# Overflow-column bucket tables built on GpSimd beside the Vector setup, and the initial credit on the bank-read semaphore granted at start-up

A Trainium2 kernel in raw Bass, reviewed for correctness before it was run.

## The reference

~~~python
import numpy as np
import jax
import jax.numpy as jnp
def _softmax(x, axis=-1):
    return jax.nn.softmax(x, axis=axis)
def _gelu(x):
    return jax.nn.gelu(x, approximate=True)
def _silu(x):
    return jax.nn.silu(x)
def _sigmoid(x):
    return jax.nn.sigmoid(x)
def _layernorm(x, axis=-1, eps=1e-05):
    m = jnp.mean(x, axis=axis, keepdims=True)
    v = jnp.var(x, axis=axis, keepdims=True)
    return (x - m) / jnp.sqrt(v + eps)
def _scatter_add(tgt, idx, src, axis=0):
    return tgt.at[idx].add(src)
def _segment_sum(src, seg, n):
    return jax.ops.segment_sum(src, seg, n)
kernel_name = 'mk_gnn_ffn_d1_gnn_r8_20da40'
def setup_inputs(seed: int=0):
    np.random.seed(seed)
    _w = jnp.asarray
    def _rec_inputs():
        import jax
        import jax.numpy as jnp
        _gk = jax.random.key(seed)
        x = -6.415e-05 + 1 * jax.random.normal(jax.random.fold_in(_gk, 1), (1250, 512), jnp.float32)
        src = jax.random.randint(jax.random.fold_in(_gk, 2), (20000,), 0, 1250, jnp.int32)
        dst = jax.random.randint(jax.random.fold_in(_gk, 3), (20000,), 0, 1250, jnp.int32)
        _o = jnp.argsort(dst, stable=True)
        src = src[_o]
        dst = dst[_o]
        edge_weight1 = -0.00598325 + 0.997157 * jax.random.normal(jax.random.fold_in(_gk, 12), (20000, 1), jnp.float32)
        return (x, src, dst, edge_weight1)
    x, src, dst, edge_weight1 = _rec_inputs()
    def _L0_gnn_setup():
        import jax, jax.numpy as jnp
        import numpy as np
        N, D, E, L = (2500, 512, 20000, 4)
        BN_EPS = 1e-05
        def _gine_layer(x, src, dst, edge_attr, eps, We, be, W1, b1, gamma, beta, W2, b2):
            e = edge_attr @ We + be
            m = jax.nn.relu(x[src] + e)
            agg = jax.ops.segment_sum(m, dst, num_segments=x.shape[0])
            h = ((1.0 + eps) * x + agg) @ W1 + b1
            mu = jnp.mean(h, axis=0)
            var = jnp.mean(jnp.square(h - mu), axis=0)
            h = (h - mu) * jax.lax.rsqrt(var + BN_EPS) * gamma + beta
            h = jax.nn.relu(h)
            return jax.nn.relu(h @ W2 + b2)
        key = jax.random.key(seed)
        ks = jax.random.split(key, 10)
        x = jax.random.normal(ks[0], (N, D), dtype=jnp.float32)
        edge_index = jax.random.randint(ks[1], (2, E), 0, N, dtype=jnp.int64)
        edge_attr = jax.random.normal(ks[2], (E, 1), dtype=jnp.float32)
        s1 = 1.0 / np.sqrt(D)
        params = {'eps': jnp.zeros((L,), jnp.float32), 'We': jax.random.normal(ks[3], (L, 1, D), jnp.float32) * 1.0, 'be': jnp.zeros((L, D), jnp.float32), 'W1': jax.random.normal(ks[4], (L, D, D), jnp.float32) * s1, 'b1': jnp.zeros((L, D), jnp.float32), 'gamma': jnp.ones((L, D), jnp.float32), 'beta': jnp.zeros((L, D), jnp.float32), 'W2': jax.random.normal(ks[5], (L, D, D), jnp.float32) * s1, 'b2': jnp.zeros((L, D), jnp.float32)}
        return {'x': x, 'edge_index': edge_index, 'edge_attr': edge_attr, **params}
    _L0_gnn_all = _L0_gnn_setup()
    _L0_gnn_in = {k: v for k, v in _L0_gnn_all.items() if k in ('eps', 'We', 'be', 'W1', 'b1', 'gamma', 'beta', 'W2', 'b2')}
    del _L0_gnn_all
    def _L0_ffn_setup():
        import jax, jax.numpy as jnp
        import numpy as np
        E = 64
        K = 2
        D = 512
        H = 256
        NSH = 2
        ROUTE_SCALE = 2.5
        CAP = 1024
        STD = 0.02
        key = jax.random.key(seed)
        ks = jax.random.split(key, 8)
        x = jax.random.normal(ks[0], (4, 256, D), dtype=jnp.float32)
        gate_w = jax.random.normal(ks[1], (E, D), dtype=jnp.float32) * STD
        w1 = jax.random.normal(ks[2], (E, D, H), dtype=jnp.float32) * STD
        w3 = jax.random.normal(ks[3], (E, D, H), dtype=jnp.float32) * STD
        w2 = jax.random.normal(ks[4], (E, H, D), dtype=jnp.float32) * STD
        sw1 = jax.random.normal(ks[5], (D, H * NSH), dtype=jnp.float32) * STD
        sw3 = jax.random.normal(ks[6], (D, H * NSH), dtype=jnp.float32) * STD
        sw2 = jax.random.normal(ks[7], (H * NSH, D), dtype=jnp.float32) * STD
        return {'x': x, 'gate_w': gate_w, 'w1': w1, 'w3': w3, 'w2': w2, 'sw1': sw1, 'sw3': sw3, 'sw2': sw2}
    _L0_ffn_all = _L0_ffn_setup()
    _L0_ffn_in = {k: v for k, v in _L0_ffn_all.items() if k in ('gate_w', 'w1', 'w3', 'w2', 'sw1', 'sw3', 'sw2')}
    del _L0_ffn_all
    return {'x': x, 'src': src, 'dst': dst, 'edge_weight1': edge_weight1, 'L0_gnn_eps': _L0_gnn_in['eps'], 'L0_gnn_We': _L0_gnn_in['We'], 'L0_gnn_be': _L0_gnn_in['be'], 'L0_gnn_W1': _L0_gnn_in['W1'], 'L0_gnn_b1': _L0_gnn_in['b1'], 'L0_gnn_gamma': _L0_gnn_in['gamma'], 'L0_gnn_beta': _L0_gnn_in['beta'], 'L0_gnn_W2': _L0_gnn_in['W2'], 'L0_gnn_b2': _L0_gnn_in['b2'], 'L0_ffn_gate_w': _L0_ffn_in['gate_w'], 'L0_ffn_w1': _L0_ffn_in['w1'], 'L0_ffn_w3': _L0_ffn_in['w3'], 'L0_ffn_w2': _L0_ffn_in['w2'], 'L0_ffn_sw1': _L0_ffn_in['sw1'], 'L0_ffn_sw3': _L0_ffn_in['sw3'], 'L0_ffn_sw2': _L0_ffn_in['sw2']}
def reference(x, src, dst, edge_weight1, L0_gnn_eps, L0_gnn_We, L0_gnn_be, L0_gnn_W1, L0_gnn_b1, L0_gnn_gamma, L0_gnn_beta, L0_gnn_W2, L0_gnn_b2, L0_ffn_gate_w, L0_ffn_w1, L0_ffn_w3, L0_ffn_w2, L0_ffn_sw1, L0_ffn_sw3, L0_ffn_sw2):
    import jax
    import jax.numpy as jnp
    def _L0_gnn_ref(x, edge_index, edge_attr, eps, We, be, W1, b1, gamma, beta, W2, b2):
        import jax, jax.numpy as jnp
        import numpy as np
        N, D, E, L = (2500, 512, 20000, 4)
        BN_EPS = 1e-05
        def _gine_layer(x, src, dst, edge_attr, eps, We, be, W1, b1, gamma, beta, W2, b2):
            e = edge_attr @ We + be
            m = jax.nn.relu(x[src] + e)
            agg = jax.ops.segment_sum(m, dst, num_segments=x.shape[0])
            h = ((1.0 + eps) * x + agg) @ W1 + b1
            mu = jnp.mean(h, axis=0)
            var = jnp.mean(jnp.square(h - mu), axis=0)
            h = (h - mu) * jax.lax.rsqrt(var + BN_EPS) * gamma + beta
            h = jax.nn.relu(h)
            return jax.nn.relu(h @ W2 + b2)
        src, dst = (edge_index[0], edge_index[1])
        for l in range(L):
            x = _gine_layer(x, src, dst, edge_attr, eps[l], We[l], be[l], W1[l], b1[l], gamma[l], beta[l], W2[l], b2[l])
        return x
    def _L0_ffn_ref(x, gate_w, w1, w3, w2, sw1, sw3, sw2):
        import jax, jax.numpy as jnp
        import numpy as np
        E = 64
        K = 2
        D = 512
        H = 256
        NSH = 2
        ROUTE_SCALE = 2.5
        CAP = 1024
        STD = 0.02
        bs, slen, d = x.shape
        xf = x.reshape(-1, d)
        logits = xf @ gate_w.T
        scores = jax.nn.sigmoid(logits.astype(jnp.float32))
        top_scores, top_idx = jax.lax.top_k(scores, K)
        top_scores = top_scores / (top_scores.sum(-1, keepdims=True) + 1e-20)
        top_scores = top_scores * ROUTE_SCALE
        flat_e = top_idx.reshape(-1)
        x_pairs = jnp.repeat(xf, K, axis=0)
        oh = jax.nn.one_hot(flat_e, E, dtype=jnp.int32)
        pos = jnp.take_along_axis(jnp.cumsum(oh, axis=0), flat_e[:, None], axis=1)[:, 0] - 1
        buf = jnp.zeros((E, CAP, d), dtype=xf.dtype).at[flat_e, pos].set(x_pairs, mode='drop')
        h = jax.nn.silu(jnp.einsum('ecd,edh->ech', buf, w1)) * jnp.einsum('ecd,edh->ech', buf, w3)
        y = jnp.einsum('ech,ehd->ecd', h, w2)
        valid = (pos < CAP)[:, None]
        y_pairs = jnp.where(valid, y[flat_e, jnp.minimum(pos, CAP - 1)], 0.0)
        routed = (y_pairs.reshape(-1, K, d) * top_scores[..., None].astype(xf.dtype)).sum(axis=1)
        shared = jax.nn.silu(xf @ sw1) * (xf @ sw3) @ sw2
        return (shared + routed).reshape(bs, slen, d)
    edge_index = jnp.stack([src, dst])
    x = x + _L0_gnn_ref(_layernorm(x, axis=-1), edge_index, edge_weight1, L0_gnn_eps, L0_gnn_We, L0_gnn_be, L0_gnn_W1, L0_gnn_b1, L0_gnn_gamma, L0_gnn_beta, L0_gnn_W2, L0_gnn_b2)
    x = x + _L0_ffn_ref(_layernorm(x, axis=-1)[None], L0_ffn_gate_w, L0_ffn_w1, L0_ffn_w3, L0_ffn_w2, L0_ffn_sw1, L0_ffn_sw3, L0_ffn_sw2)[0]
    return x
_drawn_inputs = setup_inputs
def setup_inputs(seed=0):
    import zlib
    import numpy as np
    out = dict(_drawn_inputs(seed))
    spreads = {'L0_gnn_eps': (0.0, 0.8),
     'L0_gnn_be': (0.0, 0.1),
     'L0_gnn_b1': (0.0, 0.8),
     'L0_gnn_gamma': (1.0, 0.2),
     'L0_gnn_beta': (0.0, 0.1),
     'L0_gnn_b2': (0.0, 0.1)}
    factors = {}
    for name, (base, spread) in spreads.items():
        noise = np.random.default_rng([zlib.crc32(name.encode()), seed]).standard_normal(out[name].shape)
        drawn = base * np.exp(spread * noise) if base else spread * noise
        out[name] = jnp.asarray(drawn.astype(out[name].dtype))
    for name, factor in factors.items():
        out[name] = (out[name] * factor).astype(out[name].dtype)
    return out
~~~

## The kernel before

This version passed the check below.

Parts that the change does not touch are left out, as marked.

~~~python
import concourse.bass as bass
from concourse import mybir
from contextlib import ExitStack
F32, BF16 = mybir.dt.float32, mybir.dt.bfloat16
I32, U32 = mybir.dt.int32, mybir.dt.uint32
ALU = mybir.AluOpType
ACT = mybir.ActivationFunctionType
AX = mybir.AxisListType
P = 128
N, D, E, L = 1250, 512, 20000, 4
NT = -(-N // P)
NP = NT * P
LAST = N - (NT - 1) * P
KC = D // P
EP = 125
EC = E // EP
BN_EPS = LN_EPS = 1e-5
HB = NT // 2
HALF_MAX = (E - 1) // P + 1 + HB - 1
MAIN = [-(-E * HB * P // N // P) + HB // 2 + 1 + 3, -(-E * (N - HB * P) // N // P) + HB // 2 + 3]
MT = sum(MAIN)
RING = 8
assert MT % RING == 0
PARTS = [0, P, 3 * P, 6 * P, NP]
PRE = 2 * RING
BODY = 2 * KC * RING
assert PRE + BODY <= MAIN[1]
OVER = [HALF_MAX - m for m in MAIN]
OV0 = [MT + RING, MT + RING + OVER[0]]
COLS = MT + RING + sum(OVER)
B_AT = 1024
FULL = -(-E // P)
RROWS = FULL + 1
PADP = 32
PADS = RROWS * P - E
assert PADS % PADP == 0
NX, KX, HX = 64, 2, 256
CAP = 1024
SCALE = 2.5
XOVER = (N * KX - 1) // P
XT = NX + XOVER
XC = HX // P
WR = 4
EARLY = 4
REC = 4
# ... lines 46 to 67 left out
def build(nc, x, src, dst, ew, eps, We, be, W1, b1, gamma, beta, W2, b2,
          gate_w, xw1, xw3, xw2, sw1, sw3, sw2, out, scratch):
    xb_dram, rec_dram, xn_dram, tok_dram, y_dram = scratch
    with ExitStack() as ctx:
        def sb(name, shape, dt=F32):
            return ctx.enter_context(nc.sbuf_tensor(name, shape, dt))
        def sem(name):
            return ctx.enter_context(nc.semaphore(name))
# ... lines 76 to 103 left out
        srcE, ewE, slotF, slotT, slotI, recE, memb, cumu = inside(
            turned, [(EP, (EC,), t) for t in (I32, F32, F32, F32, U32)]
            + [(EP, (EC, REC), F32), (EP, (NT + 1, EC), F32), (EP, (NT, EC), F32)])
        vrow, brow, tmpc, padrec = inside(
            hidden_, [(P, (COLS,), F32)] * 3 + [(PADP, (PADS // PADP, REC), F32)])
        dstE, buckI, buckE = inside(rows, [(EP, (EC + 1,), t) for t in (I32, I32, F32)])
        lg, both, run, pos, slotm, oh0 = inside(
# ... lines 111 to 131 left out
        TS = sb("TS", [P, NT])
        Dd = sb("Dd", [P, NT + 1])
        DD = sb("DD", [P, NT])
        bankI = sb("bankI", [P, COLS], I32)
        NCH = -(-COLS // P)
        rowsel = sb("rowsel", [P, NCH], U32)
# ... lines 138 to 140 left out
        ccol = sb("ccol", [P, NCH, NT])
        idxT = sb("idxT", [P, COLS], U32)
        wT = sb("wT", [P, COLS])
        dloc = sb("dloc", [P, COLS])
        rec4 = sb("rec4", [EP, 4, REC])
        idx4 = sb("idx4", [EP, 4], U32)
# ... lines 147 to 195 left out
        eovI = sb("eovI", [P, XOVER], I32)
        nov = sb("nov", [P, 1], I32)
        shsig = sb("shsig", [P, 2, 320])
        w13 = sb("w13", [P, WR, KC, 2, HX])
        w2e = sb("w2e", [P, WR, XC, D])
        icur = sb("icur", [P, WR], I32)
        xe = ring[:, 0:WR, :]
        ps = ctx.enter_context(nc.psum_tensor("ps", [P, 8, D], F32))
        s_idle = sem("idle")
        s_const = sem("constants")
        s_colid = sem("column_numbers")
        s_zro = sem("zero_bf16")
        s_ldx = sem("x_loaded")
        s_ldd = sem("destinations_loaded")
        s_lde = sem("edges_loaded")
        s_padm = sem("pad_records_made")
        s_rec = sem("records_made")
        s_recw = sem("records_stored")
        s_slot = sem("slots_known")
        s_rot = sem("row_totals_known")
        s_cntp = sem("counts_summed")
        s_uns = sem("order_known")
        s_rsel = sem("row_numbers_ready")
        s_pc = sem("pool_constants")
        s_c4 = sem("pool_copies")
        s_gen = sem("dve_slots_chain")
        s_scat = sem("records_scattered")
        s_rowg = sem("record_rows_gathered")
        s_plane = sem("record_planes_turned")
        s_idx = sem("sources_ready")
        s_tab = sem("tile_tables_ready")
        s_dve = sem("dve_chain")
        s_act = sem("act_chain")
        s_res = sem("residual_added")
        s_ln = sem("layernorm_sums")
        s_lnq = sem("layernorm_roots")
        s_lwe = sem("We_loaded")
        s_lw1 = sem("W1_loaded")
        s_lw2 = sem("W2_b2_loaded")
        s_lbe = sem("be_loaded")
        s_ldv = sem("vectors_loaded")
        s_vt = sem("vectors_turned")
        s_vec = sem("layer_vectors_ready")
        s_sg = sem("staged")
        s_st = sem("x_be_stored")
        s_first = sem("first_indices")
        s_g = [sem(f"gathered{k}") for k in range(RING)]
        s_y = sem("messages_summed")
        s_m = sem("messages_ready")
        s_free = sem("ring_slots_free")
        s_zero = sem("acc_zeroed")
        s_hin = sem("aggregate_read")
        s_tr = sem("bank_filled")
        s_ra = sem("bank_read_by_act")
        s_rd = sem("bank_read_by_dve")
        s_var = sem("bn_variance")
        s_root = sem("bn_root")
        s_bn = sem("bn_ready")
        s_gt = sem("hidden_ready")
        s_xs = sem("x_relu")
        s_og = [sem(f"over_gathered{h}") for h in range(2)]
# ... lines 257 to 312 left out
        def hold(engine, s, value):
            engine.wait_ge(s, value)
            engine.sem_inc(s_idle, 1)
        def halves(l):
            return [(h, sum(MAIN[:h]), MAIN[h] // RING, MAIN[h] % RING) for h in range(2)]
        block = ctx.enter_context(nc.Block())
        @block.sync
        def _(sp):
# ... lines 321 to 349 left out
            with sp.Fori(0, L) as l:
# ... lines 351 to 354 left out
                for t in range(NT):
                    hold(sp, s_sg, l * NT + t + 1)
                    sp.dma_start(xb_dram[t * P:(t + 1) * P, :], hin[:, t, :]).then_inc(s_st, 16)
                hold(sp, s_rd, 10 + l * NT)
                sp.dma_start(w2s[:, :, :], W2[bass.ds(l, 1), :, :].rearrange("o (k p) n -> p (o k) n", p=P)).then_inc(s_lw2, 16)
                sp.dma_start(b2b[:, :], b2[bass.ds(l, 1), :].rearrange("o d -> (o d)").partition_broadcast(P)).then_inc(s_lw2, 16)
# ... lines 361 to 365 left out
            sp.dma_start(xres[0:LAST, NT - 1, :], x[(NT - 1) * P:N, :]).then_inc(s_ldx, 16)
            sp.wait_ge(s_rd, 10 + L * NT)
            sp.dma_start(w1s[:, :, :], sw1.rearrange("(p k) n -> p k n", k=KC)).then_inc(s_swl, 16)
            sp.dma_start(w3s[:, :, :], sw3.rearrange("(p k) n -> p k n", k=KC)).then_inc(s_swl, 16)
# ... lines 370 to 412 left out
            sp.wait_ge(s_out, 16 * NT)
        @block.gpsimd
        def _(pool):
            nc.gpsimd.memset(dstE[:, EC:EC + 1], 1 << 20).then_inc(s_const, 1)
            nc.gpsimd.memset(hin[:, NT - 1, :], 0.0).then_inc(s_const, 1)
            nc.gpsimd.memset(padrec[:, :, :], 0.0).then_inc(s_pc, 1)
            nc.gpsimd.memset(recE[:, :, 3], 0.0).then_inc(s_rec, 1)
            nc.gpsimd.memset(ones[:, :], 1.0).then_inc(s_pc, 1)
            nc.gpsimd.memset(ident[:, :], 0.0).then_inc(s_pc, 1)
            pool.wait_ge(s_pc, 3)
            nc.gpsimd.memset(padrec[:, :, 1], 65536.0).then_inc(s_padm, 1)
            nc.gpsimd.iota(colid[:, :], [[P, NCH]], base=0, channel_multiplier=1,
                           allow_small_or_imprecise_dtypes=True).then_inc(s_colid, 1)
            nc.gpsimd.affine_select(out=below[:, :], in_=ones[:, :], compare_op=ALU.is_gt, fill=0.0, base=0,
                                    pattern=[[1, P]], channel_multiplier=-1).then_inc(s_const, 1)
            nc.gpsimd.affine_select(out=ident[:, :], in_=ident[:, :], compare_op=ALU.not_equal, fill=1.0, base=0,
                                    pattern=[[-1, P]], channel_multiplier=1).then_inc(s_const, 1)
            nc.gpsimd.iota(lane[:, :], [[1, P]], base=0, channel_multiplier=0,
                           allow_small_or_imprecise_dtypes=True).then_inc(s_const, 1)
            for a, n, v in ((0, MAIN[0], 0), (MAIN[0], MAIN[1], B_AT), (MT, RING, 0),
                            (OV0[0], OVER[0], MAIN[0]), (OV0[1], OVER[1], B_AT + MAIN[1])):
                nc.gpsimd.iota(vrow[:, a:a + n], [[1, n]], base=v, channel_multiplier=0,
                               allow_small_or_imprecise_dtypes=True).then_inc(s_const, 1)
            nc.gpsimd.affine_select(out=valid[:, :], in_=ones[:, 0:1], compare_op=ALU.is_gt, fill=0.0, base=LAST,
                                    pattern=[[0, 1]], channel_multiplier=-1).then_inc(s_const, 1)
            nc.gpsimd.iota(tokid[:, :], [[P, NT]], base=0, channel_multiplier=1).then_inc(s_const, 1)
            pool.wait_ge(s_uns, 1)
            pool.wait_ge(s_recw, 32)
            recs = rec_dram.rearrange("r (e c) -> (r e) c", c=REC)
            unsorted = pool.value_load(unsI[0:1, 0:1], min_val=0, max_val=E)
            def scatter(i):
                nc.gpsimd.tensor_copy(rec4[:, :, :], recE[:, bass.ds(i * 4, 4), :]).then_inc(s_c4, 1)
                nc.gpsimd.tensor_copy(idx4[:, :], slotI[:, bass.ds(i * 4, 4)]).then_inc(s_c4, 1)
                hold(pool, s_c4, i * 2 + 2)
                for k in range(4):
                    pool.indirect_dma_start(recs, bass.IndirectOffsetOnAxis(ap=idx4[:, k:k + 1], axis=0),
                                            rec4[:, k, :], None).then_inc(s_scat, 16)
            with pool.If(unsorted > 0):
                pool.wait_ge(s_slot, 1)
                scatter(0)
                with pool.Fori(1, EC // 4) as i:
                    hold(pool, s_scat, 64 * i)
                    scatter(i)
                pool.wait_ge(s_scat, 64 * (EC // 4))
            pool.wait_ge(s_rsel, 1)
            for c in range(NCH):
                n = min(P, COLS - c * P)
                pool.indirect_dma_start(ring[0:n, c, :], None, rec_dram,
                                        bass.IndirectOffsetOnAxis(ap=rowsel[0:n, c:c + 1], axis=0)).then_inc(s_rowg, 16)
            needed = [pool.value_load(flagI[0:1, h:h + 1], min_val=0, max_val=HALF_MAX) for h in range(2)]
            with pool.Fori(0, L) as l:
                hold(pool, s_st, (l + 1) * NT * 16)
                def gather(t, k):
                    hold(pool, s_free, l * MT + t + 1)
                    pool.indirect_dma_start(ring[:, k, :], None, xb_dram,
                                            bass.IndirectOffsetOnAxis(ap=cur[:, k:k + 1], axis=0)).then_inc(s_g[k], 16)
                for h, first, groups, rest in halves(l):
                    with pool.Fori(0, groups) as g:
                        for k in range(RING):
                            gather(first + g * RING + k, (first + k) % RING)
                    for k in range(rest):
                        gather(first + groups * RING + k, (first + k) % RING)
                    with pool.If(needed[h] > MAIN[h]):
                        with pool.Fori(0, OVER[h]) as o:
                            hold(pool, s_ou[h], l * OVER[h] + o + 1)
                            nc.gpsimd.tensor_copy(ovi[:, :], idxT[:, bass.ds(o + OV0[h], 1)]).then_inc(s_oi[h], 1)
                            hold(pool, s_oi[h], l * OVER[h] + o + 1)
                            pool.indirect_dma_start(ovx[:, :], None, xb_dram,
                                                    bass.IndirectOffsetOnAxis(ap=ovi[:, :], axis=0)).then_inc(s_og[h], 16)
            pool.wait_ge(s_const, 12)
            pool.wait_ge(s_ztw, 16)
            pool.wait_ge(s_tabx, 1)
            for k in range(KX):
                for t in range(NT):
                    n = min(P, N - t * P)
                    pool.indirect_dma_start(tok_dram, bass.IndirectOffsetOnAxis(ap=tabx[0:n, k, t:t + 1], axis=0),
                                            tokid[0:n, t:t + 1], None).then_inc(s_scx, 16)
            pool.wait_ge(s_tok, 16)
            pool.wait_ge(s_xnw, 16 * NT)
            def tokens(g, k):
                if not isinstance(g, int):
                    hold(pool, s_tx, (g - 1) * WR + k + 1)
                nc.gpsimd.tensor_copy(icur[:, k:k + 1], tokT[:, bass.ds(g * WR + k, 1)]).then_inc(s_ic, 1)
                hold(pool, s_ic, g * WR + k + 1)
                pool.indirect_dma_start(xe[:, k, :], None, xn_dram,
                                        bass.IndirectOffsetOnAxis(ap=icur[:, k:k + 1], axis=0)).then_inc(s_xg[k], 16)
            for k in range(WR):
# ... lines 500 to 505 left out
            with pool.If(over > 0):
                pool.wait_ge(s_tx, NX)
                def over_tokens(o):
                    if not isinstance(o, int):
                        hold(pool, s_vp, o * 4)
                    nc.gpsimd.tensor_copy(icur[:, 0:1], tokT[:, bass.ds(o + NX, 1)]).then_inc(s_vi, 1)
                    hold(pool, s_vi, o + 1)
                    pool.indirect_dma_start(xe[:, 0, :], None, xn_dram,
                                            bass.IndirectOffsetOnAxis(ap=icur[:, 0:1], axis=0)).then_inc(s_vg, 16)
                over_tokens(0)
# ... lines 516 to 521 left out
            for u in range(KX * NT):
                at_least(pool, s_fa2, u - RING + 1)
                n = min(P, N - u // KX * P)
                pool.indirect_dma_start(ring[0:n, u % RING, :], None, y_dram,
                                        bass.IndirectOffsetOnAxis(ap=slotx[0:n, u % KX, u // KX:u // KX + 1], axis=0)
                                        ).then_inc(s_yg[u % RING], 16)
        @block.scalar
        def _(act):
# ... lines 530 to 545 left out
            act.wait_ge(s_first, 1)
            act.sem_inc(s_free, RING)
            act.sem_inc(s_xs, NT)
            with act.Fori(0, L) as l:
                def message(t, k):
# ... lines 551 to 553 left out
                def turned_in(t, bank):
                    act.wait_ge(s_tr, l * 36 + (t if t < HB else t - HB + 13) + 1)
                    nc.scalar.copy(hinT[:, :, t * P:(t + 1) * P],
                                   ps[:, bank, :].rearrange("p (k n) -> p k n", k=KC)).then_inc(s_ra, 1)
                def product(h, q, c, bank):
                    act.wait_ge(s_tr, l * 36 + h * 13 + HB + q * KC + c + 1)
                    nc.scalar.activation(h1T[:, c, bass.ds(q * 320 + h * HB * P, 320)], ps[:, bank, 0:320], ACT.Identity,
                                         bias=vec[:, 0, c:c + 1]).then_inc(s_ra, 1)
                with act.Fori(0, MAIN[0] // RING) as g:
# ... lines 563 to 573 left out
                for t in range(PRE):
                    message(MAIN[0] + t, (MAIN[0] + t) % RING)
                    if t % RING == RING - 1:
                        for b in range(3) if t < RING else range(3, HB):
                            turned_in(b, 5 + b % 3)
                with act.Fori(0, 2) as q:
# ... lines 580 to 585 left out
                overflow(1)
                for b in range(HB):
                    turned_in(HB + b, 5 + (13 + b) % 3)
                for q in range(2):
                    for c in range(KC):
                        product(1, q, c, 5 + (13 + HB + q * KC + c) % 3)
                act.wait_ge(s_var, 1 + l + 1)
                nc.scalar.activation(bsq[:, :], bve[:, :], ACT.Sqrt).then_inc(s_root, 1)
# ... lines 594 to 639 left out
            with act.Fori(1, NX // WR - 1) as g:
                for k in range(WR):
                    step(g, k)
            for k in range(WR + 1):
                step(NX // WR - 1 + k // WR, k % WR)
            act.wait_ge(s_xrt, 1)
            over = act.value_load(nov[0:1, 0:1], min_val=0, max_val=XOVER)
            with act.If(over > 0):
                act.wait_ge(s_ys[0], 16 * (NX // WR))
                def over_act(o):
                    act.wait_ge(s_vp, o * 4 + 1)
                    nc.scalar.copy(xeT[:, 0, :, :].rearrange("p k n -> p (k n)"), ps[:, 0, :]).then_inc(s_va, 1)
                    act.wait_ge(s_vp, o * 4 + 2)
                    nc.scalar.activation(sg[:, 0, :], ps[:, 2, 0:HX], ACT.Sigmoid).then_inc(s_va, 1)
                    act.wait_ge(s_vp, o * 4 + 4)
                    at_least(act, s_vs, o * 16)
                    nc.scalar.copy(ysb[:, 0, :], ps[:, 6, :]).then_inc(s_va, 1)
                over_act(0)
                with act.Fori(1, XOVER) as o:
                    over_act(o)
        @block.vector
        def _(dve):
            chain = Chain(dve, s_dve)
            V = nc.vector
            def rsqrt_step():
                chain(V.reciprocal(t1[:, :], t1[:, :]))
                chain(V.tensor_tensor(t2[:, :], t1[:, :], t1[:, :], ALU.mult))
                chain(V.tensor_tensor(t2[:, :], t2[:, :], t0[:, :], ALU.mult))
                chain(V.tensor_scalar(t2[:, :], t2[:, :], -0.5, 1.5, ALU.mult, ALU.add))
                chain(V.tensor_tensor(t1[:, :], t1[:, :], t2[:, :], ALU.mult))
            dve.sem_inc(s_hin, 1)
            dve.sem_inc(s_var, 1)
            V.memset(zeros_h[:, :], 0.0).then_inc(s_zro, 1)
            V.memset(ztab[:, :], 0).then_inc(s_ztab, 1)
            chain(V.memset(zrow[:, :], 0.0))
            dve.wait_ge(s_colid, 1)
            chain(V.tensor_copy(vcol[:, :], colid[:, :]))
            shift = 0
            for a, v in ((MAIN[0], B_AT), (MT, 0), (OV0[0], MAIN[0]), (OV0[1], B_AT + MAIN[1])):
                chain(V.tensor_scalar(tcol[:, :], colid[:, :], float(a), float(v - a - shift), ALU.is_ge, ALU.mult))
                chain(V.tensor_tensor(vcol[:, :], vcol[:, :], tcol[:, :], ALU.add))
                shift = v - a
            dve.wait_ge(s_ldd, 32)
            chain(V.tensor_scalar(buckI[:, :], dstE[:, :], 7, None, ALU.arith_shift_right))
            chain(V.tensor_copy(buckE[:, :], buckI[:, :]))
            for b in range(NT):
                chain.mark(V.tensor_scalar(memb[:, b, :], buckE[:, 0:EC], float(b), None, ALU.is_equal))
            chain(V.tensor_tensor(memb[:, NT, :], buckE[:, 0:EC], buckE[:, 1:EC + 1], ALU.is_gt))
            V.tensor_reduce(rowtot[:, :], memb[:, :, :], AX.X, ALU.add).then_inc(s_rot, 1)
            dve.wait_ge(s_cntp, 2)
            chain(V.tensor_copy(cnt[:, :], ps[:, 1, 0:NT + 1]))
            V.tensor_copy(unsI[:, :], cnt[0:1, NT:NT + 1]).then_inc(s_uns, 1)
            chain(V.tensor_tensor_scan(upto[:, :], cnt[:, 0:NT], zrow[:, 0:NT], 0.0, ALU.add, ALU.add))
            chain(V.tensor_tensor(start[:, :], upto[:, :], cnt[:, 0:NT], ALU.subtract))
            chain.mark(V.tensor_copy(rowI[:, 0, :], start[:, :]))
            chain(V.tensor_scalar(rowI[:, 1, :], upto[:, :], -1.0, None, ALU.add))
            chain(V.tensor_scalar(rowI[:, :, :], rowI[:, :, :], 7, None, ALU.arith_shift_right))
            chain(V.tensor_copy(row01[:, :, :], rowI[:, :, :]))
            chain(V.scalar_tensor_tensor(tiles[:, :], row01[:, 1, :], 1.0, row01[:, 0, :], ALU.add, ALU.subtract))
            for h in range(2):
                s = slice(h * HB, (h + 1) * HB)
                chain(V.tensor_tensor_scan(TS[:, s], tiles[:, s], zrow[:, 0:HB], float(h * B_AT), ALU.add, ALU.add))
            chain.mark(V.tensor_scalar(flagI[0:1, 0:1], TS[0:1, HB - 1:HB], 0.0, None, ALU.add))
            chain(V.tensor_scalar(flagI[0:1, 1:2], TS[0:1, NT - 1:NT], float(-B_AT), None, ALU.add))
            chain.mark(V.memset(Dd[:, 0:1], 0.0))
            chain(V.tensor_tensor(TS[:, :], TS[:, :], tiles[:, :], ALU.subtract))
            chain(V.tensor_tensor(Dd[:, 1:NT + 1], row01[:, 0, :], TS[:, :], ALU.subtract))
            chain(V.tensor_tensor(DD[:, :], Dd[:, 1:NT + 1], Dd[:, 0:NT], ALU.subtract))
            cols = [P, NCH, NT]
            chain(V.tensor_tensor(ccol[:, :, :], vcol[:, :].unsqueeze(2).broadcast_to(cols),
                                  TS[:, :].unsqueeze(1).broadcast_to(cols), ALU.is_ge))
            chain(V.tensor_tensor(ccol[:, :, :], ccol[:, :, :], DD[:, :].unsqueeze(1).broadcast_to(cols), ALU.mult))
            chain(V.tensor_reduce(tcol[:, :], ccol[:, :, :], AX.X, ALU.add))
            chain(V.tensor_tensor(tcol[:, :], tcol[:, :], vcol[:, :], ALU.add))
            V.tensor_scalar(rowsel[:, :], tcol[:, :], float(FULL), None, ALU.min).then_inc(s_rsel, 1)
            needed = [dve.value_load(flagI[0:1, h:h + 1], min_val=0, max_val=HALF_MAX) for h in range(2)]
            unsorted = dve.value_load(unsI[0:1, 0:1], min_val=0, max_val=E)
            with dve.If(unsorted > 0):
                slots = Chain(dve, s_gen)
                slots(V.tensor_tensor(prior[:, :], ps[0:EP, 0, 0:NT], start[0:EP, :], ALU.add))
                for b in range(NT):
                    slots(V.tensor_tensor_scan(cumu[:, b, :], memb[:, b, :], zrow[0:EP, :], 0.0, ALU.add, ALU.add))
                    slots(V.tensor_scalar(slotT[:, :], cumu[:, b, :], prior[:, b:b + 1], -1.0, ALU.add, ALU.add))
                    slots(V.tensor_tensor(slotT[:, :], slotT[:, :], memb[:, b, :], ALU.mult))
                    if b == 0:
                        slots(V.tensor_copy(slotF[:, :], slotT[:, :]))
                    else:
                        slots(V.tensor_tensor(slotF[:, :], slotF[:, :], slotT[:, :], ALU.add))
                V.tensor_copy(slotI[:, :], slotF[:, :]).then_inc(s_slot, 1)
            dve.wait_ge(s_ldx, 48)
            for t in range(NT):
                chain.mark(V.bn_stats(st[:, t, :], hin[:, t, :]))
            chain.wait()
            for t in range(NT):
                chain.mark(V.bn_aggr(mv[:, t, :], st[:, t, :]))
            chain.wait()
            V.tensor_scalar(t0[:, :], mv[:, :, 1], LN_EPS, None, ALU.add).then_inc(s_ln, 1)
            dve.wait_ge(s_lnq, 1)
            rsqrt_step()
            V.scalar_tensor_tensor(t2[:, :], mv[:, :, 0], -1.0, t1[:, :], ALU.mult, ALU.mult).then_inc(s_ln, 1)
            dve.wait_ge(s_lbe, 16)
            for t in range(NT):
                dve.wait_ge(s_xn0, t + 1)
                V.tensor_tensor(hin[:, t, :], xs[:, t, :], beb[:, :], ALU.add).then_inc(s_sg, 1)
            dve.wait_ge(s_plane, 1)
            V.tensor_copy(idxT[:, :], ps[:, 0, 0:COLS]).then_inc(s_idx, 1)
            chain(V.tensor_copy(wT[:, :], ps[:, 2, 0:COLS]))
            chain(V.tensor_scalar(epsb[:, :], epsb[:, :], 1.0, None, ALU.add))
            dve.wait_ge(s_const, 11)
            chain(V.tensor_scalar(brow[:, :], vrow[:, :], 0.0, -1.0, ALU.mult, ALU.add))
            for b in range(NT):
                chain(V.scalar_tensor_tensor(brow[:, :], vrow[:, :], TS[:, b:b + 1], brow[:, :], ALU.is_ge, ALU.add))
            V.scalar_tensor_tensor(dloc[:, :], brow[:, :], float(-P), ps[:, 1, 0:COLS], ALU.mult, ALU.add).then_inc(s_tab, 1)
            chain(V.tensor_scalar(tmpc[:, :], vrow[:, :], float(B_AT), float(-HB), ALU.is_ge, ALU.mult))
            V.tensor_tensor(bankI[:, :], tmpc[:, :], brow[:, :], ALU.add).then_inc(s_tab, 1)
            dve.wait_ge(s_tab, 2)
            dve.wait_ge(s_vt, 1)
            chain(V.tensor_copy(vecs[:, :, :, :].rearrange("p v l c -> p (v l c)"), ps[:, 7, 0:3 * L * KC]))
            dve.wait_ge(s_gt4, 1)
            chain(V.tensor_copy(gT[:, :, :].rearrange("p k e -> p (k e)"), ps[:, 6, 0:KC * NX]))
            dve.sem_inc(s_rd, 10)
            with dve.Fori(0, L) as l:
                chain.enter(l, CH_LAYER)
                V.tensor_copy(vec[:, :, :], vecs[:, :, bass.ds(l, 1), :].rearrange("p v o c -> p v (o c)")).then_inc(s_vec, 1)
                hold(dve, s_lwe, (l + 1) * 16)
                def edges(t, k, turn):
                    dve.wait_ge(s_g[k], (l * (MT // RING) + turn + 1) * 16)
                    V.tensor_scalar(oneh[:, k, :], lane[:, :], dloc[:, bass.ds(t, 1)], None, ALU.is_equal).then_inc(s_y, 1)
                    V.scalar_tensor_tensor(ring[:, k, :], web[:, :], wT[:, bass.ds(t, 1)], ring[:, k, :],
                                           ALU.mult, ALU.add).then_inc(s_y, 1)
                for h, first, groups, rest in halves(l):
                    with dve.Fori(0, groups) as g:
                        for k in range(RING):
                            edges(first + g * RING + k, (first + k) % RING, g + (first + k) // RING)
                    for k in range(rest):
                        edges(first + groups * RING + k, (first + k) % RING, groups + (first + k) // RING)
                    with dve.If(needed[h] > MAIN[h]):
                        with dve.Fori(0, OVER[h]) as o:
                            dve.wait_ge(s_og[h], (l * OVER[h] + o + 1) * 16)
                            V.tensor_scalar(ovh[:, :], lane[:, :], dloc[:, bass.ds(o + OV0[h], 1)], None,
                                            ALU.is_equal).then_inc(s_oy[h], 1)
                            V.scalar_tensor_tensor(ovx[:, :], web[:, :], wT[:, bass.ds(o + OV0[h], 1)], ovx[:, :],
                                                   ALU.mult, ALU.add).then_inc(s_oy[h], 1)
                        hold(dve, s_ou[h], (l + 1) * OVER[h] + 1)
                    dve.wait_ge(s_free, RING + l * MT + first + MAIN[h])
                    for b in range(HB):
                        t = h * HB + b
                        if h == 0:
                            dve.wait_ge(s_xs, l * NT + NT)
                        V.scalar_tensor_tensor(hin[:, t, :], xs[:, t, :], epsb[:, bass.ds(l, 1)], ps[:, b, :],
                                               ALU.mult, ALU.add).then_inc(s_hin, 1)
                for h in range(2):
                    for q in range(2):
                        for c in range(KC):
                            a = h * HB * P + q * 320
                            n = min(320, N - a)
                            dve.wait_ge(s_ra, l * 26 + h * 13 + HB + q * KC + c + 1)
                            chain.mark(V.bn_stats(bst[:, c, h * 2 + q, :], h1T[:, c, a:a + n]))
                hold(dve, s_dve, chain.count())
                for c in range(KC):
                    chain.mark(V.bn_aggr(bmv[:, c, :], bst[:, c, :, :].rearrange("p a b -> p (a b)")))
                chain.wait()
                V.tensor_scalar(bve[:, :], bmv[:, :, 1], BN_EPS, None, ALU.add).then_inc(s_var, 1)
                dve.wait_ge(s_root, l + 1)
                chain(V.reciprocal(brs[:, :], bsq[:, :]))
# ... lines 805 to 812 left out
                def second(t):
                    dve.wait_ge(s_tr, l * 36 + 26 + t + 1)
                    return V.tensor_tensor(xs[:, t, :], ps[:, 5 + (26 + t) % 3, :], b2b[:, :], ALU.add).then_inc(s_rd, 1)
                with dve.If(l < L - 1):
                    hold(dve, s_lbe, (l + 2) * 16)
                    for t in range(NT):
                        second(t)
                        dve.wait_ge(s_rd, 10 + l * NT + t + 1)
                        V.scalar_tensor_tensor(hin[:, t, :], xs[:, t, :], 0.0, beb[:, :], ALU.max, ALU.add).then_inc(s_sg, 1)
                with dve.If(l > L - 2):
                    dve.wait_ge(s_ldx, 80)
                    for t in range(NT):
                        second(t)
                        dve.wait_ge(s_rd, 10 + (L - 1) * NT + t + 1)
                        V.scalar_tensor_tensor(xs[:, t, :], xs[:, t, :], 0.0, xres[:, t, :], ALU.max, ALU.add).then_inc(s_res, 1)
                        dve.wait_ge(s_res, t * 2 + 1)
# ... lines 829 to 833 left out
            chain.wait()
            V.tensor_scalar(t0[:, :], mv[:, :, 1], LN_EPS, None, ALU.add).then_inc(s_ln, 1)
            dve.wait_ge(s_lnq, 2)
            rsqrt_step()
# ... lines 838 to 844 left out
            chain.wait()
            dve.sem_inc(s_gat, 1)
            for t in range(NT):
                chain.mark(V.max_index(i8[:, t, :], m8[:, t, :], lg[:, t, :]))
# ... lines 849 to 851 left out
            for k in range(KX):
                chain(V.tensor_tensor(oh[k][:, :, :], lane[:, 0:NX].unsqueeze(1).broadcast_to(every),
                                      i8f[:, :, k:k + 1].broadcast_to(every), ALU.is_equal))
                chain(V.tensor_scalar(oh[k][:, NT - 1, :], oh[k][:, NT - 1, :], valid[:, :], None, ALU.mult))
            chain(V.tensor_tensor(both[:, :, :], oh[0][:, :, :], oh[1][:, :, :], ALU.add))
            chain(V.memset(run[:, 0, :], 0.0))
            for t in range(NT):
                chain(V.tensor_tensor(run[:, t + 1, :], run[:, t, :], both[:, t, :], ALU.add))
            V.tensor_scalar(b128[:, :], lane[:, 0:NX], float(P), None, ALU.mult).then_inc(s_run, 1)
            def shared(u):
                q, c = divmod(u, KC)
# ... lines 863 to 872 left out
            chain(V.tensor_copy(cntx[:, :], ps[:, 3, 256:256 + NX]))
            chain(V.tensor_scalar(ovn[:, :], cntx[:, :], float(P - 1), None, ALU.add))
            chain(V.tensor_copy(ovnI[:, :], ovn[:, :]))
            chain(V.tensor_scalar(ovnI[:, :], ovnI[:, :], 7, None, ALU.arith_shift_right))
            chain(V.tensor_copy(ovn[:, :], ovnI[:, :]))
            chain(V.tensor_scalar(ovn[:, :], ovn[:, :], -1.0, 0.0, ALU.add, ALU.max))
            chain(V.tensor_tensor_scan(ovs[:, :], ovn[:, :], zrow[:, 0:NX], 0.0, ALU.add, ALU.add))
            chain(V.tensor_copy(nov[:, :], ovs[:, NX - 1:NX]))
            chain(V.tensor_tensor(bdif[:, :], ovs[:, :], ovn[:, :], ALU.subtract))
            chain(V.tensor_scalar(bdif[:, :], bdif[:, :], float(NX - 1), float(P), ALU.add, ALU.mult))
            chain(V.tensor_tensor(bdif[:, :], bdif[:, :], b128[:, :], ALU.subtract))
            shared(2)
# ... lines 885 to 897 left out
            chain(V.tensor_scalar(selI[:, :, :], selI[:, :, :], P - 1, None, ALU.bitwise_and))
            V.scalar_tensor_tensor(tabx[:, :, :], selI[:, :, :], float(XT), hiI[:, :, :], ALU.mult, ALU.add).then_inc(s_tabx, 1)
            dve.wait_ge(s_sgm, 1)
            chain(V.tensor_tensor(gden[:, :], sgm[:, :, 0], sgm[:, :, 1], ALU.add))
# ... lines 902 to 969 left out
        def _(pe):
            T = nc.tensor
# ... lines 972 to 989 left out
            last.then_inc(s_gt4, 1)
            pe.wait_ge(s_tab, 2)
            pe.wait_ge(s_zro, 1)
            pe.sem_inc(s_ou[0], 1)
            pe.sem_inc(s_ou[1], 1)
            with pe.Fori(0, L) as l:
# ... lines 996 to 1005 left out
                def freed(u):
                    if u < 3:
                        pe.wait_ge(s_rd, 10 + (l * NT) + (u - 3 + 1 + 0) + 0)
                    elif u - 3 < 26:
                        pe.wait_ge(s_ra, l * 26 + u - 3 + 1)
                    else:
                        pe.wait_ge(s_rd, 10 + l * NT + u - 3 - 26 + 1)
                def overflow(h):
                    with pe.If(needed[h] > MAIN[h]):
# ... lines 1015 to 1048 left out
                with pe.Fori(0, 2) as q:
                    for c in range(KC):
                        for k in range(RING):
                            add(MAIN[0] + PRE + (q * KC + c) * RING + k, (MAIN[0] + k) % RING)
                            if k == RING // 2 - 1:
                                pe.wait_ge(s_ra, l * 26 + q * KC + c + HB + (0 if c < 1 else -1))
                                product(0, q, c, 6 + c % 2)
                for t in range(MAIN[0] + PRE + BODY, MT):
# ... lines 1057 to 1059 left out
                for b in range(HB):
                    turn_in(HB + b, 13 + b)
                pe.wait_ge(s_ra, l * 26 + 13 + HB)
                for q in range(2):
                    for c in range(KC):
# ... lines 1065 to 1186 left out
CH_LAYER = 16 + 4 + 6
_INS = ["x", "src", "dst", "edge_weight1", "L0_gnn_eps", "L0_gnn_We", "L0_gnn_be", "L0_gnn_W1", "L0_gnn_b1",
        "L0_gnn_gamma", "L0_gnn_beta", "L0_gnn_W2", "L0_gnn_b2", "L0_ffn_gate_w", "L0_ffn_w1", "L0_ffn_w3",
        "L0_ffn_w2", "L0_ffn_sw1", "L0_ffn_sw3", "L0_ffn_sw2"]
def kernel(**inputs):
# ... lines 1192 to 1196 left out
    for name in _INS:
        a = np.ascontiguousarray(inputs[name])
        arrays[f"in_{name}"] = a
        args.append(nc.dram_tensor(f"in_{name}", a.shape, mybir.dt.from_np(a.dtype), kind="ExternalInput").ap())
    out = nc.dram_tensor("out", (N, D), F32, kind="ExternalOutput").ap()
    scratch = [nc.dram_tensor("x_rows", (NP, D), F32).ap(), nc.dram_tensor("records", (RROWS, P * REC), F32).ap(),
               nc.dram_tensor("token_rows", (NP, D), F32).ap(), nc.dram_tensor("token_table", (P * XT, 1), I32).ap(),
               nc.dram_tensor("expert_rows", (XT * P, D), F32).ap()]
# ... lines 1205 to 1207 left out
~~~

## The change

The setup before the layer loop runs a long serial chain on the Vector engine that turns column numbers into bucket numbers for all 330 columns. The change gives the 154 overflow columns to GpSimd, which is idle after issuing the record gathers, and leaves the Vector engine the first 176. A new semaphore, `s_brow`, orders the GpSimd steps and hands the result back before `dloc` is formed. The initial ten counts of `s_rd` move to the head of the Vector program, so the first W2 and b2 loads need not wait for the end of setup.

~~~diff
--- before.py
+++ after.py
@@ -222,8 +222,9 @@
         s_scat = sem("records_scattered")
         s_rowg = sem("record_rows_gathered")
         s_plane = sem("record_planes_turned")
         s_idx = sem("sources_ready")
+        s_brow = sem("overflow_buckets")
         s_tab = sem("tile_tables_ready")
         s_dve = sem("dve_chain")
         s_act = sem("act_chain")
         s_res = sem("residual_added")
@@ -458,8 +459,21 @@
             for c in range(NCH):
                 n = min(P, COLS - c * P)
                 pool.indirect_dma_start(ring[0:n, c, :], None, rec_dram,
                                         bass.IndirectOffsetOnAxis(ap=rowsel[0:n, c:c + 1], axis=0)).then_inc(s_rowg, 16)
+            v, w, x1 = vrow[:, OV0[0]:COLS], brow[:, OV0[0]:COLS], tmpc[:, OV0[0]:COLS]
+            nc.gpsimd.tensor_scalar(w, v, 0.0, -1.0, ALU.mult, ALU.add).then_inc(s_brow, 1)
+            for b in range(NT):
+                pool.wait_ge(s_brow, b * 2 + 1)
+                nc.gpsimd.tensor_scalar(x1, v, TS[:, b:b + 1], None, ALU.is_ge).then_inc(s_brow, 1)
+                pool.wait_ge(s_brow, b * 2 + 2)
+                nc.gpsimd.tensor_tensor(w, w, x1, ALU.add).then_inc(s_brow, 1)
+            pool.wait_ge(s_brow, NT * 2 + 1)
+            nc.gpsimd.tensor_scalar(x1, v, float(B_AT), float(-HB), ALU.is_ge, ALU.mult).then_inc(s_brow, 1)
+            pool.wait_ge(s_brow, NT * 2 + 2)
+            nc.gpsimd.tensor_tensor(x1, x1, w, ALU.add).then_inc(s_brow, 1)
+            pool.wait_ge(s_brow, NT * 2 + 3)
+            nc.gpsimd.tensor_copy(bankI[:, OV0[0]:COLS], x1).then_inc(s_brow, 1)
             needed = [pool.value_load(flagI[0:1, h:h + 1], min_val=0, max_val=HALF_MAX) for h in range(2)]
             with pool.Fori(0, L) as l:
                 hold(pool, s_st, (l + 1) * NT * 16)
                 def gather(t, k):
@@ -666,8 +680,9 @@
                 chain(V.tensor_tensor(t2[:, :], t1[:, :], t1[:, :], ALU.mult))
                 chain(V.tensor_tensor(t2[:, :], t2[:, :], t0[:, :], ALU.mult))
                 chain(V.tensor_scalar(t2[:, :], t2[:, :], -0.5, 1.5, ALU.mult, ALU.add))
                 chain(V.tensor_tensor(t1[:, :], t1[:, :], t2[:, :], ALU.mult))
+            dve.sem_inc(s_rd, 10)
             dve.sem_inc(s_hin, 1)
             dve.sem_inc(s_var, 1)
             V.memset(zeros_h[:, :], 0.0).then_inc(s_zro, 1)
             V.memset(ztab[:, :], 0).then_inc(s_ztab, 1)
@@ -745,20 +760,21 @@
             V.tensor_copy(idxT[:, :], ps[:, 0, 0:COLS]).then_inc(s_idx, 1)
             chain(V.tensor_copy(wT[:, :], ps[:, 2, 0:COLS]))
             chain(V.tensor_scalar(epsb[:, :], epsb[:, :], 1.0, None, ALU.add))
             dve.wait_ge(s_const, 11)
-            chain(V.tensor_scalar(brow[:, :], vrow[:, :], 0.0, -1.0, ALU.mult, ALU.add))
+            a = OV0[0]
+            chain(V.tensor_scalar(brow[:, 0:a], vrow[:, 0:a], 0.0, -1.0, ALU.mult, ALU.add))
             for b in range(NT):
-                chain(V.scalar_tensor_tensor(brow[:, :], vrow[:, :], TS[:, b:b + 1], brow[:, :], ALU.is_ge, ALU.add))
+                chain(V.scalar_tensor_tensor(brow[:, 0:a], vrow[:, 0:a], TS[:, b:b + 1], brow[:, 0:a], ALU.is_ge, ALU.add))
+            dve.wait_ge(s_brow, NT * 2 + 4)
             V.scalar_tensor_tensor(dloc[:, :], brow[:, :], float(-P), ps[:, 1, 0:COLS], ALU.mult, ALU.add).then_inc(s_tab, 1)
-            chain(V.tensor_scalar(tmpc[:, :], vrow[:, :], float(B_AT), float(-HB), ALU.is_ge, ALU.mult))
-            V.tensor_tensor(bankI[:, :], tmpc[:, :], brow[:, :], ALU.add).then_inc(s_tab, 1)
+            chain(V.tensor_scalar(tmpc[:, 0:a], vrow[:, 0:a], float(B_AT), float(-HB), ALU.is_ge, ALU.mult))
+            V.tensor_tensor(bankI[:, 0:a], tmpc[:, 0:a], brow[:, 0:a], ALU.add).then_inc(s_tab, 1)
             dve.wait_ge(s_tab, 2)
             dve.wait_ge(s_vt, 1)
             chain(V.tensor_copy(vecs[:, :, :, :].rearrange("p v l c -> p (v l c)"), ps[:, 7, 0:3 * L * KC]))
             dve.wait_ge(s_gt4, 1)
             chain(V.tensor_copy(gT[:, :, :].rearrange("p k e -> p (k e)"), ps[:, 6, 0:KC * NX]))
-            dve.sem_inc(s_rd, 10)
             with dve.Fori(0, L) as l:
                 chain.enter(l, CH_LAYER)
                 V.tensor_copy(vec[:, :, :], vecs[:, :, bass.ds(l, 1), :].rearrange("p v o c -> p v (o c)")).then_inc(s_vec, 1)
                 hold(dve, s_lwe, (l + 1) * 16)
~~~

## The check

The check is the build for the chip, then a run in the instruction-level simulator with its race detector on. The run must end, and the outputs must be finite and agree with the reference within bounds. The ways it can end:

A. it passes
B. a data race: two accesses to the same memory (SBUF, PSUM or DRAM) that nothing orders, a PSUM bank conflict among them
C. a semaphore race: a wait that different increments can meet, or an increment or clear that is not ordered with a wait and can change what the wait sees
D. deadlock or hang: instructions wait on each other for ever, whether the build finds the cycle, the simulator stops, or the run times out
E. NaN or inf turns up in an output or on the way
F. wrong values: finite, but they differ from the reference by more than the check allows
G. a read of memory that was never written or still holds another tile's data, or an access out of bounds
H. the build refuses the kernel: no space, an operand or instruction that the hardware rules do not allow, or a check of the builder such as low-precision accumulation
I. the chip stops the program with an error

## The review, before the run

**Sizes.** `MAIN` is [86, 82], `MT` 168, `OVER` [75, 79], `OV0` [176, 251] and `COLS` 330. GpSimd takes columns 176..329 and the Vector engine 0..175. The slices of `brow`, `tmpc` and `bankI` are disjoint. Every column of `vrow` is filled by one of the five iotas, so no read is uninitialised.

**`s_brow` counts.** There is one increment before the loop, two per trip for ten trips, then three: 1 + 20 + 3 = 24. The waits `b * 2 + 1`, `b * 2 + 2`, 21, 22 and 23 each name the previous increment. `dve.wait_ge(s_brow, NT * 2 + 4)` is 24. The reuse of `x1` on the next trip is covered, since the wait for the add precedes the next compare. Safe.

**TS.** The Vector engine writes it and waits through `chain` before the `rowsel` instruction increments `s_rsel`. GpSimd waits `s_rsel` first. Safe.

**brow and bankI to their readers.** The Vector engine waits for 24 before `dloc`, and `s_tab` follows. PE waits `s_tab` 2, so GpSimd's `bankI` columns are ordered through the Vector engine. The later reuse of the `hidden_` region by `h1T` comes after the same point. Safe.

**vrow on GpSimd, the least trusted place.** GpSimd itself writes `vrow` by iota. The two overflow ranges are the ninth and tenth increments of `s_const`. The new first instruction, `nc.gpsimd.tensor_scalar(w, v, 0.0, -1.0, ALU.mult, ALU.add)`, reads them with no wait on `s_const`. The Vector engine waits `s_const` 11 for the same data, and GpSimd's own `pool.wait_ge(s_const, 12)` stands after the layer loop.

The waits in between are `s_uns` 1, `s_recw` 32 and `s_rsel` 1, plus waits inside the unsorted branch, which sorted destinations skip. Through the Vector engine, `s_rsel` leads back to `s_colid`, whose iota precedes the `vrow` iotas, and to `s_cntp` from PE. PE needs `below` for the counts, which is the third increment of `s_const`. A wait of 3 or 4 there would not cover counts 9 and 10.

Program order on one engine does not publish a write: every other dependent GpSimd or Vector pair here has a semaphore, including `pool.wait_ge(s_pc, 3)` and each `s_brow` step. The Trainium skill's VectorE page says a same-engine read after write needs a semaphore even though the pipe drains. The read is ordered only if a hidden PE or SP wait happens to ask for at least 10. In real time the iotas finish long before, so values should be right; the detector would be what objects.

**Early `dve.sem_inc(s_rd, 10)`.** PE's `freed(u)` for u = 0, 1, 2 in layer 0 waits for 8, 9 and 10, so it no longer waits for the Vector reads of banks 7 (`vecs`) and 6 (`gT`). The first PE writes to banks 5..7 in the loop are transposes of `hin`, which must wait `s_hin`. Those increments follow the two chained copies in Vector order, so the banks stay protected. For l > 0 the numbers are unchanged.

**SP.** `hold(sp, s_rd, 10 + l * NT)` passes at once for l = 0, so `w2s` and `b2b` load right after staging. This is harmless unless either shares bytes with a gate or vector staging buffer in the omitted allocation lines. A second, smaller doubt.

**Deadlock.** GpSimd issues the record gathers before the new arithmetic and needs only `TS`. The Vector engine's wait on 24 has no path back. Safe.

**Numerics.** Small integers in fp32, and the final `tensor_copy` to int32 is exact. The reused names `a`, `v`, `w` and `x1` clash with no closure shown. The GpSimd operands are all in SBUF.

A 0.33, B 0.55, C 0.02, D 0.02, E 0.01, F 0.02, G 0.02, H 0.03, I 0.00

Forecast: B

## The result

The version failed with a data race.

~~~text
RaceCondition: Single-core race (core 0)
READ(hidden_) without proper synchronization with prior op WRITE(hidden_) which is Pool instruction #20, but this READ is only synchronized with Pool instructions through #16.
Prior Instruction I-440 :  PL Iota out=[dt.float32@hidden__set+176:[[5120, 128], [1, 75]]] pattern=[[1, 75]] base=86 channel_multiplier=0  update:S[constants]++1
Current Instruction I-534 :  PL TensorScalarPtr out=[dt.float32@hidden__set+506:[[5120, 128], [1, 154]]] in=[dt.float32@hidden__set+176:[[5120, 128], [1, 154]], 0, -1] op0=AluOpType.mult reverse0=False op1=AluOpType.add reverse1=False apply_transpose=False is_tensor_scalar_addr=False is_scalar_tensor_tensor=False is_tensor_tensor_scan=False negate_second_output=False  update:S[overflow_buckets]++1
~~~

## The repair

A later version passed the same check. Against the failing version:

~~~diff
--- before.py
+++ after.py
@@ -454,18 +454,19 @@
                 with pool.Fori(1, EC // 4) as i:
                     hold(pool, s_scat, 64 * i)
                     scatter(i)
                 pool.wait_ge(s_scat, 64 * (EC // 4))
             pool.wait_ge(s_rsel, 1)
             for c in range(NCH):
                 n = min(P, COLS - c * P)
                 pool.indirect_dma_start(ring[0:n, c, :], None, rec_dram,
                                         bass.IndirectOffsetOnAxis(ap=rowsel[0:n, c:c + 1], axis=0)).then_inc(s_rowg, 16)
+            pool.wait_ge(s_const, 12)
             v, w, x1 = vrow[:, OV0[0]:COLS], brow[:, OV0[0]:COLS], tmpc[:, OV0[0]:COLS]
             nc.gpsimd.tensor_scalar(w, v, 0.0, -1.0, ALU.mult, ALU.add).then_inc(s_brow, 1)
             for b in range(NT):
                 pool.wait_ge(s_brow, b * 2 + 1)
                 nc.gpsimd.tensor_scalar(x1, v, TS[:, b:b + 1], None, ALU.is_ge).then_inc(s_brow, 1)
                 pool.wait_ge(s_brow, b * 2 + 2)
                 nc.gpsimd.tensor_tensor(w, w, x1, ALU.add).then_inc(s_brow, 1)
             pool.wait_ge(s_brow, NT * 2 + 1)
             nc.gpsimd.tensor_scalar(x1, v, float(B_AT), float(-HB), ALU.is_ge, ALU.mult).then_inc(s_brow, 1)
~~~

## Why

The fault is the first new GpSimd instruction, `nc.gpsimd.tensor_scalar(w, v, 0.0, -1.0, ALU.mult, ALU.add)`. Its input `v` is `vrow[:, OV0[0]:COLS]`, columns 176 to 329. GpSimd itself wrote those columns with the fourth and fifth iotas of the `for a, n, v in (...)` loop. No wait between those iotas and this read covers them.

The message fits this to the column:
- The prior write starts at `hidden__set+176`, is 75 wide and has `base=86`. That is the range `(OV0[0], OVER[0], MAIN[0])`.
- The read takes 154 columns from 176, which is 75 + 79.
- Its output at 506 is `brow` column 176, since 330 + 176 = 506.

Counting increments of `s_const` in code order gives `dstE` 1, `hin` 2, `below` 3, `ident` 4, `lane` 5, the five `vrow` iotas 6 to 10, `valid` 11 and `tokid` 12. The racing iota is therefore the ninth.

The tool says the read is ordered only through Pool instruction #16 and that the write is #20. Counting back four instructions from the racing iota passes the three earlier `vrow` iotas and reaches the `lane` iota, if the numbering takes every instruction once. Some wait reached through `s_uns`, `s_recw` or `s_rsel` then covers `s_const` up to about 5. Which wait that is lies in lines left out.

Before the change, in the lines shown, only the Vector engine read `vrow`, after `dve.wait_ge(s_const, 11)`. The change moved part of that reading to GpSimd and left the wait behind on the Vector engine. GpSimd's own `pool.wait_ge(s_const, 12)` stood only after the layer loop. The new chain orders its own steps through `s_brow`, but nothing orders its first input.

The repair adds one line, `pool.wait_ge(s_const, 12)`, ahead of the first new instruction. Twelve is the total of the increments in the program shown, all from GpSimd, so the wait passes only when all five `vrow` iotas have completed.

This is a true ordering, not a silencing of the check. It also covers the second overflow iota, the tenth increment, which the same instruction reads and which the run did not get to report. It cannot deadlock, because all twelve instructions precede it in GpSimd's program and need nothing that comes after it. A wait for 10 should order the same data if GpSimd's increments come in program order (not run).

The repair leaves everything else alone, and that version passed. So the `s_brow` counts, the split at column 176 and the early `dve.sem_inc(s_rd, 10)` needed no change for the check to pass. The failing run does not show whether the values it would have produced were right.

## On a chip

The evidence does not settle whether a chip would be harmed. The Trainium skill's GPSIMD Engine Reference says that completion of one Pool instruction does not hold back the next, but the stale read it reports as measured is of partitions that a different core wrote, and it says that for iota each core works on its own 16 partitions; here reader and writer of each partition would be the same core. The code also puts the wait on `s_rsel`, hence a long Vector chain, between the two, so a stale read looks unlikely, though nothing shown guarantees it.

## The review in hindsight

The review found the fault and chose the right letter. The deciding step was to list the waits that GpSimd passes between the iotas and the new read, and to number the `s_const` increments: "A wait of 3 or 4 there would not cover counts 9 and 10." The tool's #16 against #20 is consistent with that, as far as its numbering can be read.

One support was weak. The review leaned on the VectorE page's rule about a same-engine read after write, while the engine here is GpSimd. The nearer GPSIMD page describes a hazard between different cores, so the cited rule does not by itself show harm on this engine. The absent wait was enough for the race detector.

The second doubt, over `s_rd` and the early W2 load, did not matter, because the repaired version keeps that line and passed.

## What to carry to other kernels

When work moves from one engine to another, list every wait that stood before the old code and ask which inputs each one covered; in the new place each of those inputs must again be ordered by a wait or an explicit drain. This holds even when the new engine is the one that wrote the input, since the race detector did not take GpSimd's program order as ordering an iota before a later read. Number the increments of the shared semaphore and compare the writer's number with the highest value that the reader is known to have waited for.
